# A change to a kernel

A Trainium2 kernel in raw Bass. Each change is traced through the code before it is run; then its result is given, and at the end why.

## The inputs

The reference program's inputs, by name, type and shape:

~~~text
x: float32 [32, 128, 128]
ctx_1024: float32 [32, 128, 128]
mask_BxS2_ff0: float32 [32, 128]
g_xattn: float32 [1]
g_ffn: float32 [1]
L0_xattn_wq: float32 [128, 128]
L0_xattn_bq: float32 [128]
L0_xattn_wk: float32 [128, 128]
L0_xattn_bk: float32 [128]
L0_xattn_wv: float32 [128, 128]
L0_xattn_bv: float32 [128]
L0_xattn_wo: float32 [128, 128]
L0_xattn_bo: float32 [128]
L0_ffn_gate_w: float32 [128, 8]
L0_ffn_w1: float32 [8, 128, 512]
L0_ffn_w3: float32 [8, 128, 512]
L0_ffn_w2: float32 [8, 512, 128]
~~~

## The kernel

This version passes the check below. Parts that the changes do not touch are left out, as marked.

~~~python
from contextlib import ExitStack
import numpy as np
import concourse.bass as bass
from concourse import mybir
P = 128
F32 = mybir.dt.float32
BF16 = mybir.dt.bfloat16
I32 = mybir.dt.int32
U32 = mybir.dt.uint32
ALU = mybir.AluOpType
ACT = mybir.ActivationFunctionType
AX = mybir.AxisListType
# ... lines 13 to 17 left out
def build(nc, x, ctx_in, mask_in, g_xattn, g_ffn, wq, bq, wk, bk, wv, bv, wo, bo, gate_w, w1, w3, w2, out):
    B, S, D = x.shape
    E, _, F = w1.shape
    assert S == P and D == P
    DK = D // H
    T = B * S
    GB = 4
    NG = B // GB
    GT = GB * S
    FC = F // P
    SCALE = float(1.0 / np.sqrt(DK))
# ... lines 29 to 35 left out
    assert WINDOW == QUART and 2 * GLOBAL == QUART and ROWS_K + PARTS <= WIN_AT[1] and ROWS_X <= P
# ... lines 37 to 41 left out
    NT = 2 * T // P + E - 1
    CAP = T + P
    XW = D + 2
    X_IDX, X_GATE = D, D + 1
    XE = D + E + 1
    X_MEAN = XE - 1
# ... lines 48 to 54 stand in the diff
    with ExitStack() as stack:
        def sb(name, shape, dt=F32):
            return stack.enter_context(nc.sbuf_tensor(name, shape, dt))
        def sem(name):
            return stack.enter_context(nc.semaphore(name))
# ... lines 60 to 66 left out
        stats = sb_early("stats", [P, B, 6])
        mv = sb_early("mv", [P, B, 2])
        rstd = sb_early("rstd", [P, B])
        std_x = sb_early("std_x", [P, B])
        shift = sb_early("shift", [P, B])
        cg = sb_early("cg", [P, 2, GB, D])
        xn = sb_early("xn", [P, 2, GB, D])
        xnT = sb_early("xnT", [P, 2, GT])
        ctxT = sb_early("ctxT", [P, 2, GT])
        qkf = sb_early("qkf", [P, 2, 2, GT])
        early.close()
# ... lines 78 to 84 stand in the diff
        tile_e = sb("tile_e", [P, NT], I32)
# ... lines 86 to 91 stand in the diff
        parts = w_sb_all[:].bitcast(BF16).rearrange("p g (n t) -> p g n t", t=GT)
        ident = sb("ident", [P, P])
# ... lines 94 to 102 left out
        iota_t = sb("iota_t", [P, NT])
        ones_s = sb("ones_s", [P, 2 * E])
# ... lines 105 to 110 stand in the diff
        wo_x = sb("wo_x", [P, XE])
        bo_x = sb("bo_x", [P, XE])
        gate_c = sb("gate_c", [P, E + 1])
        minus_mean = sb("minus_mean", [P, P])
        w_by_dim = {n: sb(f"w_by_dim_{n}", [P, D]) for n in ("q", "k")}
# ... lines 116 to 119 left out
        bv_row = sb("bv_row", [P, D])
        oT = sb("oT", [P, 2 * P])
        gates = sb("gates", [P, 2])
        tg = sb("tg", [P, 2])
        mrow = sb("mrow", [B, S])
# ... lines 125 to 130 stand in the diff
        rsplit = sb("rsplit", [P, 2, P // H, H])
        upper = rsplit[:].bitcast(BF16).rearrange("p u a (h w) -> p u a h w", w=2)
# ... lines 133 to 140 left out
        small_loaded = sem("small_loaded")
        WEIGHTS = 4
# ... lines 143 to 148 stand in the diff
        gates_ready = sem("gates_ready")
        xn_written = sem("xn_written")
# ... lines 151 to 157 left out
        split1 = sem("split1")
        parts_ready = sem("parts_ready")
# ... lines 160 to 186 left out
        def ctx_at(g):
# ... lines 188 to 190 left out
            return pT[:].rearrange("p h s -> p (h s)")[:, (slot - 2) * GT:(slot - 1) * GT]\
                .rearrange("p (b d) -> p b d", d=D)
# ... lines 193 to 207 left out
        def ps_qk(g, u):
            if isinstance(g, int) and g == NG - 1:
                return ps2[:, 0:2]
            return ps2[:, 2:4] if u == 0 else ps1
        def part(g, n):
            return parts[:, g, n:2 * PARTS - n:2 * PARTS - 1 - 2 * n]
        def project_sync(sp):
            x_v = x.rearrange("b s d -> s b d")
            def load_x(i):
                n = B // XCH
# ... lines 218 to 249 left out
        def window_rows(pool):
# ... lines 251 to 275 left out
            pool.affine_select(out=span, in_=span, compare_op=ALU.is_ge, fill=0.0, base=-QUART,
                               pattern=[[0, QUART]], channel_multiplier=1).then_inc(win_ready, 1)
# ... lines 278 to 283 stand in the diff
            for m in (ident, ident_b):
                pool.affine_select(out=m[:], in_=m[:], compare_op=ALU.not_equal, fill=1.0, base=0,
                                   pattern=[[-1, P]], channel_multiplier=1).then_inc(ident_ready, 1)
            window_rows(pool)
            pool.memset(minus_mean[:], -1.0 / D).then_inc(mean_ready, 1)
            pool.memset(gate_c[:, E:E + 1], -1.0 / D).then_inc(mean_ready, 1)
            pool.wait_ge(proj_loaded, 16 * PROJ)
            for n, scale in (("q", SCALE), ("k", 1.0)):
                pool.tensor_scalar(w_by_dim[n][:].rearrange("p (d h) -> p d h", h=H),
                                   w_sb[n][:].rearrange("p (h d) -> p d h", d=DK), scale, 0.0, ALU.mult, ALU.add)\
                    .then_inc(by_dim_ready, 1)
            pool.memset(va[:, :, :, DK:VW], 1.0)
# ... lines 296 to 303 left out
            def last_part(g):
                pool.wait_ge(split1, g * 2 + 2)
                pool.tensor_tensor(part(g, 2), qkf[:, g % 2], part(g, 1), ALU.subtract).then_inc(parts_ready, 1)
            pool.memset(wmask[:], 0.0).then_inc(pool_step, 1)
            pool.memset(tri[:], 1.0).then_inc(pool_step, 1)
# ... lines 309 to 314 stand in the diff
            pool.wait_ge(pool_step, 5)
            pool.memset(to_next[:, E - 1:E], -float((E - 1) * EW))
            pool.memset(to_next[:, 2 * E - 1:2 * E], 0.0)
            pool.memset(starts[:, 2 * E:2 * E + 1], float(E * CAP))
# ... lines 319 to 328 left out
            for t, pattern, base, mult in ((iota_e, [[1, E]], 0, 0), (cap_e, [[CAP, E]], 0, 0),
                                           (iota_t, [[1, NT]], 0, 0), (idx_f, [[0, 2], [S, GB]], 0, 1)):
                pool.iota(t[:], pattern, base=base, channel_multiplier=mult, allow_small_or_imprecise_dtypes=True)
            for g in range(NG - 2):
                if g == 1:
# ... lines 334 to 342 stand in the diff
                .then_inc(proj_loaded, 16)
            def std(i):
                n = B // XCH
                act.wait_ge(var_ready, i + 1)
                nc.scalar.activation(std_x[:, i * n:(i + 1) * n], mv[:, i * n:(i + 1) * n, 1], ACT.Sqrt)\
                    .then_inc(std_ready, 1)
            act.dma_start(wo_x[:, 0:D], wo).then_inc(router_loaded, 16)
            act.dma_start(bo_x[:, 0:D], bo.partition_broadcast(P)).then_inc(router_loaded, 16)
# ... lines 351 to 358 left out
            def copy_turned(g, u):
                act.wait_ge(ctx_turned, g + 1)
                nc.scalar.copy(ctxT[:, u], ps2[:, 1]).then_inc(turned_copied, 1)
                act.wait_ge(xn_turned, g + 1)
                nc.scalar.copy(xnT[:, u], ps2[:, 0]).then_inc(turned_copied, 1)
# ... lines 364 to 369 left out
            def normalise(g, u):
                act.wait_ge(shift_ready, g // 2 + 1)
                if g >= 2:
                    act.wait_ge(xn_turned, g - 1)
                for j in range(GB):
                    b = g * GB + j
                    nc.scalar.activation(xn[:, u, j], xs[:, b], ACT.Identity, bias=shift[:, b:b + 1],
                                         scale=rstd[:, b:b + 1]).then_inc(xn_written, 1)
            normalise(0, 0)
            normalise(1, 1)
# ... lines 380 to 383 left out
            nc.scalar.copy(gate_c[:, 0:E], psy[:, 0:E]).then_inc(router_ready, 1)
            nc.scalar.copy(oT[:], psy[:, P:3 * P]).then_inc(router_ready, 1)
            copy_turned(1, 1)
            normalise(2, 0)
# ... lines 388 to 392 left out
            normalise(3, 1)
# ... lines 394 to 396 left out
            normalise(4, 0)
# ... lines 398 to 400 left out
            for g in range(3, NG - 2):
                copy_turned(g + 1, (g + 1) % 2)
                normalise(g + 2, g % 2)
# ... lines 404 to 406 left out
        def project_vector(dve):
            def statistics(i):
                n = B // XCH
# ... lines 410 to 416 left out
                nc.vector.tensor_scalar(mv[:, i * n:(i + 1) * n, 1], mv[:, i * n:(i + 1) * n, 1], EPS, None,
                                        ALU.add).then_inc(var_ready, 1)
            def invert(i):
                n = B // XCH
# ... lines 421 to 436 left out
            def bias_v(g):
                dve.wait_ge(v_done, g + 1)
                nc.vector.tensor_tensor(
# ... lines 440 to 442 left out
                    ALU.add).then_inc(v_copied, 1)
            def split(g, u):
# ... lines 445 to 454 left out
                nc.vector.tensor_copy(part(g, 1), qkf[:, u]).then_inc(split1, 1)
# ... lines 456 to 475 left out
        def project_tensor(pe):
            def turn(g, u, between=None):
# ... lines 478 to 489 left out
            def project(g, u):
# ... lines 491 to 496 left out
                if not (isinstance(g, int) and g == 0):
# ... lines 498 to 502 left out
            def turn_router():
                pe.wait_ge(router_loaded, 16 * ROUTER)
                pe.wait_ge(mean_ready, 2)
                nc.tensor.matmul(psy[:, 0:E], ident[:], gate_sb[:], start=True, stop=False)
                nc.tensor.matmul(psy[:, 0:E], minus_mean[:], gate_sb[:], start=False, stop=True)
                nc.tensor.transpose(psy[:, P:2 * P], wo_x[:, 0:D], ident[:])
                nc.tensor.transpose(psy[:, 2 * P:3 * P], bo_x[:, 0:D], ident[:]).then_inc(router_turned, 1)
            def project_gates(g, u):
                pe.wait_ge(router_ready, 2)
                if not (isinstance(g, int) and g == 0):
# ... lines 513 to 518 left out
            turn(0, 0, turn_router)
            turn(1, 1)
            pe.wait_ge(proj_loaded, 16 * PROJ)
            pe.wait_ge(by_dim_ready, 2)
            for g in range(NG - 2):
                project(g, g % 2)
                project_gates(g, g % 2)
                turn(g + 2, g % 2)
# ... lines 527 to 531 left out
        squares = sb("squares", [P, D])
# ... lines 533 to 543 left out
        ed = sb("ed", [P, GB])
        ed1 = sb("ed1", [P, GB])
# ... lines 546 to 567 left out
        res_done = sem("res_done")
# ... lines 569 to 572 left out
        xr_ready = sem("xr_ready")
        xr_copied = sem("xr_copied")
        choice_step = sem("choice_step")
# ... lines 576 to 581 stand in the diff
        oh_summed = sem("oh_summed")
        gates_written = sem("gates_written")
        pos_ready = sem("pos_ready")
        rows_ready = sem("rows_ready")
        scattered = [sem(f"scattered{u}") for u in range(2)]
        AHEAD = 3
        UNROLL = 2 * GB
        LOOPS = B // UNROLL - 2
# ... lines 590 to 595 left out
        class At:
            def __init__(self, it, c):
# ... lines 598 to 603 left out
                self.turn = it * (UNROLL // GB // 2) + c // GB // 2
                self.known = isinstance(it, int)
            def plus(self, n):
                return At(self.it, self.c + n)
            def exists(self):
                return not self.known or 0 <= self.b < B
            def is_past(self, n):
                return not self.known or self.b >= n
        def batches(eng, step):
            for c in range(UNROLL):
                step(At(0, c))
            with eng.Fori(1, 1 + LOOPS) as it:
                for c in range(UNROLL):
                    step(At(it, c))
            for c in range(UNROLL):
                step(At(B // UNROLL - 1, c))
        class Group:
            def __init__(self, at, less):
# ... lines 622 to 624 left out
                self.known = at.known
            def exists(self):
                return not self.known or 0 <= self.g < NG
            def is_past(self, n):
                return not self.known or self.g >= n
        def route(at, phase):
            g = Group(at, 1)
            return g if at.j == phase and g.exists() else None
        def stand_alone(eng):
            eng.sem_inc(wait_passed[eng is nc.gpsimd], 1)
        AFTER = At(B // UNROLL - 1, UNROLL)
        LAST = Group(AFTER, 1)
        LATE = 18
        COUNTED = B - 2 * GB
        BEGUN = NG - 2
        PLANNING = tuple(COUNTED + n for n in range(1, 5))
        def begin_sums(sp, groups, n):
            sp.wait_ge(res_done, groups.stop * GB)
# ... lines 643 to 645 left out
        def attend_sync(sp):
            def load_weights(e, n):
# ... lines 648 to 655 left out
                else:
                    to = w_sb_all[:, e, 2 * F:].rearrange("p (c d) -> p c d", d=D)
# ... lines 658 to 680 left out
        def attend_tensor(pe, project_group, project_gates):
# ... lines 682 to 685 left out
            def score_max(at, banks=range(NB)):
                col = at.j * S
                if at.j % 2 == 0 and 0 in banks:
                    pe.wait_ge(qk_loaded[at.u][at.j // 2], at.turn * (16 * LOADS) + 16 * LOADS)
# ... lines 690 to 698 left out
            def turn_max(at):
                pe.wait_ge(npart_ready, at.b + 1)
                if at.is_past(3) and (r := route(at.plus(-3), 2)):
                    pe.wait_ge(rank_taken, r.g + 1)
                if at.known and at.b == COUNTED + 3:
# ... lines 704 to 706 left out
                if at.is_past(4):
                    pe.wait_ge(res_done, at.b - 3)
                elif at.known and at.b == 0:
                    pe.wait_ge(router_ready, 4)
                nc.tensor.transpose(ps_np, rsplit[:, at.c % 2].rearrange("p a h -> p (a h)"), ident[:])\
# ... lines 712 to 738 left out
            def turn_values(at):
                pe.wait_ge(oT_ready, at.b + 1)
                for n in range(2):
                    ins = nc.tensor.transpose(psm[:, n * P:(n + 1) * P], oT[:, n * P:(n + 1) * P], ident[:])
                ins.then_inc(o_turned, 1)
            def turn_attn(at):
                pe.wait_ge(attn_ready, at.b + 1)
                if at.is_past(1):
                    pe.wait_ge(res_done, at.b)
                if at.plus(3).exists():
                    pe.wait_ge(npT_ready, at.b + 4)
                nc.tensor.transpose(ps_aT, attn[:].rearrange("p h d -> p (h d)"), ident[:]).then_inc(attn_turned, 1)
            def project(at, before=None):
                pe.wait_ge(attnT_ready, at.b + 1)
                if before:
                    before()
# ... lines 755 to 767 left out
                pe.wait_ge(oh_summed, groups + 1)
                nc.tensor.matmul(ps_l[:, 0:E], ones_b[:], oh_sum[:], start=True, stop=True).then_inc(counted, 1)
# ... lines 770 to 778 stand in the diff
                    pe.wait_ge(rank_taken, NG - 1)
                    pe.wait_ge(res_done, B)
                    ranks(LAST)
                elif t == 9:
                    pe.wait_ge(rank_taken, NG)
                    count(NG)
            def step(at):
                last, ahead = at.plus(-1), at.plus(AHEAD)
                if at.exists():
                    score(at)
                if at.is_past(1) and last.exists():
                    turn_values(last)
                if ahead.exists():
# ... lines 792 to 797 stand in the diff
                    score_max(ahead, range(2, 3))
                if at.is_past(1) and last.exists():
                    turn_attn(last)
# ... lines 801 to 804 left out
                if at.is_past(1) and last.exists():
                    if (r := route(at, 2)):
                        project(last, lambda: ranks(r))
                    elif at.known and at.b == COUNTED:
                        project(last, lambda: count(EARLY))
                    else:
                        project(last)
# ... lines 812 to 828 left out
            return after, late
        def attend_scalar(act, first_part):
            def copy_max(at):
# ... lines 832 to 834 left out
                nc.scalar.copy(npT[:, at.c % 2], ps_np_upper[0:PARTS * H]).then_inc(npT_ready, 1)
# ... lines 836 to 846 left out
            def copy_values(at):
                act.wait_ge(pv_done, at.b + 1)
                nc.scalar.copy(oT[:], psm[:, 0:2 * P]).then_inc(oT_ready, 1)
            def copy_attn(at):
                act.wait_ge(attn_turned, at.b + 1)
                nc.scalar.copy(attnT[:], ps_aT).then_inc(attnT_ready, 1)
            def norm_rows(r, half):
                act.wait_ge(r_pool, r.g * 3 + 3)
                for j in range(half * (GB // 2), (half + 1) * (GB // 2)):
                    nc.scalar.activation(xr[:, r.u, 0, j, 0:D], xs[:, r.g * GB + j], ACT.Identity,
                                         bias=shift2[:, j:j + 1], scale=rstd2[:, j:j + 1]).then_inc(xr_ready, 1)
            def copy_choice(r):
                act.wait_ge(xr_ready, (r.g + 1) * GB)
                nc.scalar.copy(xr[:, r.u, 1, :, 0:D], xr[:, r.u, 0, :, 0:D]).then_inc(xr_copied, 1)
            def square(at):
                if at.is_past(1):
                    act.wait_ge(squared, at.b)
                act.wait_ge(res_done, at.b + 1)
                nc.scalar.activation(squares[:], xs[:, at.b], ACT.Square, bias=xs_all[:, at.b, X_MEAN:XE],
                                     accum_out=var2[:, at.u, at.j:at.j + 1]).then_inc(squared, 1)
            def odds(r):
                act.wait_ge(gap_ready, r.g + 1)
                nc.scalar.activation(ed[:], ed[:], ACT.Exp).then_inc(odds_ready, 1)
            def step(at):
                last, ahead = at.plus(-1), at.plus(AHEAD)
                if at.is_past(1) and last.exists():
                    copy_values(last)
# ... lines 874 to 876 left out
                if (r := route(at, 3)):
                    odds(r)
# ... lines 879 to 884 stand in the diff
                    norm_rows(r, 0)
                if (r := route(at, 3)):
                    norm_rows(r, 1)
                    copy_choice(r)
                if at.is_past(2):
# ... lines 890 to 908 stand in the diff
            nc.scalar.copy(wo_x[:, D:XE], psy[:, 0:E + 1]).then_inc(router_ready, 1)
            nc.scalar.copy(bo_x[:, D:XE], psy[:, P:P + E + 1]).then_inc(router_ready, 1)
# ... lines 911 to 914 left out
            return after, late
        def attend_vector(dve, bias_v, split, take_gates):
# ... lines 917 to 924 left out
            def residual(at):
# ... lines 926 to 928 left out
                nc.vector.scalar_tensor_tensor(out=xs_all[:, at.b], in0=ps_y, scalar=tg[:, 0:1], in1=xs_all[:, at.b],
                                               op0=ALU.mult, op1=ALU.add).then_inc(res_done, 1)
# ... lines 931 to 942 left out
            def normalise(at):
                dve.wait_ge(o_turned, at.b + 1)
                nc.vector.reciprocal(rden[:], ps_on[:, :, DK]).then_inc(rden_ready, 1)
                dve.wait_ge(rden_ready, at.b + 1)
                nc.vector.tensor_tensor(attn[:], ps_on[:, :, 0:DK], rden[:].unsqueeze(2).to_broadcast([P, H, DK]),
                                        ALU.mult).then_inc(attn_ready, 1)
            gbe = [P, GB, E]
            kgbe = [P, 2, GB, E]
            def choose(r, part):
                before = r.g * (2 * GB + 3)
                if part == 0:
                    nc.vector.tensor_copy(lg[:], xs_all[:, bass.ds(r.g * GB, GB), D:D + E]).then_inc(choice_step, 1)
                    dve.wait_ge(choice_step, before + 1)
# ... lines 956 to 958 left out
                elif part == 1:
                    dve.wait_ge(choice_step, before + GB + 1)
# ... lines 961 to 965 left out
                    nc.vector.tensor_tensor(ed[:], top[:, :, 1], top[:, :, 0], ALU.subtract).then_inc(choice_step, 1)
                else:
                    dve.wait_ge(choice_step, before + 2 * GB + 2)
# ... lines 969 to 971 left out
                    dve.wait_ge(choice_step, before + 2 * GB + 3)
                    nc.vector.tensor_tensor(ohb[:], oh[:, 0], oh[:, 1], ALU.add).then_inc(oh_ready, 1)
            def scale_gap(r):
                dve.wait_ge(r_pool, r.g * 3 + 2)
                nc.vector.tensor_tensor(ed[:], ed[:], rstd2[:], ALU.mult).then_inc(gap_ready, 1)
            def take_ranks(r):
                dve.wait_ge(ranked, r.g + 1)
                nc.vector.tensor_tensor(rank[:], ps_l.rearrange("p (b e) -> p b e", e=E),
                                        cap_e[:].unsqueeze(1).to_broadcast(gbe), ALU.add).then_inc(rank_taken, 1)
                dve.wait_ge(rank_taken, r.g + 1)
            def places(r, part):
                if part == 0:
                    nc.vector.tensor_tensor(tmp[:], oh[:], rank[:].unsqueeze(1).to_broadcast(kgbe), ALU.mult)
                    nc.vector.tensor_reduce(new_oh[:], ohb[:].rearrange("p b e -> p e b"), AX.X, ALU.add)\
                        .then_inc(place_step, 1)
                elif part == 1:
                    dve.wait_ge(place_step, r.g * 4 + 1)
                    nc.vector.tensor_reduce(posf[:], tmp[:], AX.X, ALU.add).then_inc(place_step, 1)
                    nc.vector.tensor_tensor(oh_sum[:], oh_sum[:], new_oh[:], ALU.add).then_inc(oh_summed, 1)
                else:
                    dve.wait_ge(odds_ready, r.g + 1)
                    nc.vector.tensor_scalar(ed1[:], ed[:], 1.0, None, ALU.add).then_inc(place_step, 1)
                    dve.wait_ge(place_step, r.g * 4 + 3)
                    nc.vector.reciprocal(ed1[:], ed1[:]).then_inc(place_step, 1)
            def step(at):
# ... lines 997 to 1010 stand in the diff
                    if part == 2:
                        split_max(ahead if ahead.exists() else None, out)
                        if (r := route(at, 2)):
                            take_ranks(r)
                            scale_gap(r)
                        if at.known and at.b == COUNTED:
                            dve.wait_ge(counted, 1)
                            nc.vector.tensor_copy(cnt[:], ps_l[:, 0:E]).then_inc(count_taken, 1)
                    if chosen:
                        choose(chosen, part)
                    if placed:
                        places(placed, part)
                if at.known and at.b in PLANNING:
                    plan_sure(dve, PLANNING.index(at.b))
            def after(part):
                if part == 0:
                    normalise(AFTER.plus(-1))
# ... lines 1028 to 1040 stand in the diff
            split(NG - 2, 0)
            bias_v(NG - 2)
            take_gates(NG - 2)
# ... lines 1044 to 1054 left out
            return after, late
        def attend_gpsimd(pool, last_part):
            def add_bias(g):
                rows = xs_all[:, bass.ds(g * GB, GB)]
                pool.tensor_tensor(rows, rows, bo_x[:].unsqueeze(1).to_broadcast([P, GB, XE]), ALU.add)\
                    .then_inc(bias_added, 1)
            def copy_v(at):
# ... lines 1062 to 1064 left out
                pool.tensor_copy(vst[:, at.c % 2].rearrange("p i (s w) -> p (i s) w", w=VS)[:, :, 0:VW],
                                 va[:, at.b]).then_inc(vst_ready, 1)
            def route_std(r):
                pool.wait_ge(squared, (r.g + 1) * GB)
                stand_alone(pool)
                pool.tensor_scalar(rstd2[:], var2[:, r.u], 1.0 / D, EPS, ALU.mult, ALU.add).then_inc(r_pool, 1)
                pool.wait_ge(r_pool, r.g * 3 + 1)
                pool.tensor_tensor(rstd2[:], rstd2[:], minus_half[:], ALU.pow).then_inc(r_pool, 1)
# ... lines 1073 to 1075 left out
            def route_tokens(r):
                pool.tensor_copy(xr_u[:, r.u, :, :, X_IDX], idx_f[:]).then_inc(rows_ready, 1)
                pool.wait_ge(rows_ready, r.g * 2 + 1)
                stand_alone(pool)
# ... lines 1080 to 1087 stand in the diff
                    .then_inc(gates_written, 1)
                pool.wait_ge(gates_written, r.g * 2 + 1)
                stand_alone(pool)
                pool.tensor_tensor(xr[:, r.u, 1, :, X_GATE], xr[:, r.u, 0, :, X_GATE], ed[:], ALU.mult)\
                    .then_inc(gates_written, 1)
            def scatter(r, rows):
# ... lines 1094 to 1098 left out
                for n in rows:
                    j, k = n // 2, n % 2
                    pool.indirect_dma_start(
                        out=rows_d, out_offset=bass.IndirectOffsetOnAxis(ap=pos[:, r.u, k, j:j + 1], axis=0),
                        in_=xr[:, r.u, k, j], in_offset=None).then_inc(scattered[r.u], 16)
# ... lines 1104 to 1109 left out
            def step(at):
                sent = Group(at, 2)
                if at.plus(1).exists():
                    copy_v(at.plus(1))
                if at.known and at.b + 1 < NG:
                    add_bias(at.b + 1)
                if (r := route(at, 2)):
                    route_std(r)
                    route_tokens(r)
                if at.known and at.b == 2:
                    padding_rows()
                if sent.exists():
                    if at.j == 0:
                        place_rows(sent)
                    scatter(sent, (range(0, 2), range(2, 5), range(5, 7), range(7, 8))[at.j])
                if at.j == 3 and sent.exists() and (not at.known or sent.g + 2 < NG):
                    pool.wait_ge(scattered[sent.u], sent.half * (2 * GB * 16) + 2 * GB * 16)
# ... lines 1127 to 1133 left out
            pool.tensor_scalar(bo_x[:], bo_x[:], tg[:, 0:1], 0.0, ALU.mult, ALU.add).then_inc(pool_step, 1)
            pool.wait_ge(pool_step, 9)
            add_bias(0)
            def late(t):
                n = t - (LATE - 2 * GB)
                if t < GB:
# ... lines 1140 to 1145 stand in the diff
                place_rows(Group(AFTER, 2))
                scatter(Group(AFTER, 2), range(GB))
                route_std(LAST)
                route_tokens(LAST)
            batches(pool, step)
            return after, late
# ... lines 1152 to 1163 left out
        assert SURE < NT and (NT - SURE) * 2 * E <= GT * H // 4
# ... lines 1165 to 1175 left out
        def tiles_of(dve, rounding):
            plan_then(dve, nc.vector.tensor_scalar(cnt_f[:], cnt[:], float(rounding), None, ALU.add))
# ... lines 1178 to 1180 left out
        def run_ends(dve, n):
            plan_then(dve, nc.vector.tensor_tensor_scan(run_end[:, 0:n], ones_s[:, 0:n], runs[:, 0:n], 0.0,
                                                        ALU.mult, ALU.add))
            plan_then(dve, nc.vector.scalar_tensor_tensor(out=jump[:, 0:n], in0=runs[:, 0:n], scalar=-float(P),
                                                          in1=starts[:, 1:n + 1], op0=ALU.mult, op1=ALU.add))
            plan_then(dve, nc.vector.tensor_tensor(jump[:, 0:n], jump[:, 0:n], starts[:, 0:n], ALU.subtract))
        def place_tiles(dve, lo, hi, n, part):
            shape = [P, hi - lo, n]
            is_past, by = (t[:, 0:(hi - lo) * n].rearrange("p (t n) -> p t n", n=n) for t in (past, past_by))
            if part == 0:
# ... lines 1191 to 1194 left out
            elif part == 1:
                plan_then(dve, nc.vector.tensor_reduce(tile_ef[:, lo:hi], by, AX.X, ALU.add))
# ... lines 1197 to 1200 left out
                plan_then(dve, nc.vector.tensor_scalar(stays[:, at:hi], stays[:, at:hi], -16.0, 16.0,
                                                       ALU.mult, ALU.add))
                plan_then(dve, nc.vector.tensor_copy(behind[:, at:hi], stays[:, at:hi]))
            elif part == 2:
                plan_then(dve, nc.vector.tensor_tensor(by, is_past, jump[:, 0:n].unsqueeze(1).to_broadcast(shape),
                                                       ALU.mult))
            else:
                plan_then(dve, nc.vector.tensor_reduce(tile_f[:, lo:hi], by, AX.X, ALU.add))
                plan_then(dve, nc.vector.scalar_tensor_tensor(out=tile_f[:, lo:hi], in0=iota_t[:, lo:hi],
                                                              scalar=float(P), in1=tile_f[:, lo:hi],
                                                              op0=ALU.mult, op1=ALU.add))
                nc.vector.tensor_copy(tile_r[:, lo:hi], tile_f[:, lo:hi]).then_inc(planned, 1)
                dve.wait_ge(planned, 1 if lo == 0 else 2)
        def plan_sure(dve, part):
            if part == 0:
                dve.wait_ge(count_taken, 1)
                tiles_of(dve, 0)
            elif part == 1:
                plan_then(dve, nc.vector.tensor_copy(runs[:, 0:E], nt_f[:]))
                plan_then(dve, nc.vector.tensor_copy(starts[:, 0:E], cap_e[:]))
                plan_then(dve, nc.vector.scalar_tensor_tensor(out=starts[:, E:2 * E], in0=nt_f[:], scalar=float(P),
                                                              in1=cap_e[:], op0=ALU.mult, op1=ALU.add))
                run_ends(dve, E)
            else:
                dve.wait_ge(scored, (B - GB) * NB)
                for n in range(2 * part - 4, 2 * part - 2):
                    place_tiles(dve, 0, SURE, E, n)
        def plan_rest(dve, part):
            if part == 0:
                dve.wait_ge(counted, 2)
                plan_then(dve, nc.vector.tensor_copy(cnt[:], ps_l[:, 0:E]))
                plan_then(dve, nc.vector.tensor_tensor(end_f[:], cnt[:], cap_e[:], ALU.add))
                nc.vector.tensor_copy(end_i[:], end_f[:]).then_inc(end_ready, 1)
            elif part == 1:
                tiles_of(dve, P - 1)
            elif part == 2:
                plan_then(dve, nc.vector.tensor_tensor(runs[:, E:2 * E], nt_f[:], runs[:, 0:E], ALU.subtract))
                run_ends(dve, 2 * E)
            elif part <= 6:
                place_tiles(dve, SURE, NT, 2 * E, part - 3)
# ... lines 1241 to 1250 left out
        xg_u = xg[:].bitcast(U32)
# ... lines 1252 to 1255 left out
        xg_loaded = [sem(f"xg_loaded{u}") for u in range(RING)]
        xg_turned = sem("xg_turned")
        xgT_ready = sem("xgT_ready")
        gate_done = sem("gate_done")
        up_done = sem("up_done")
        w13_ready = sem("w13_ready")
        silu_done = sem("silu_done")
# ... lines 1263 to 1275 stand in the diff
                for c in range(lo, lo + RING):
                    step(it * RING + c, c % RING, it + c // RING)
            for t in range(lo + turns * RING, hi):
                step(t, t % RING, t // RING)
        def expert(eng, t):
# ... lines 1281 to 1287 stand in the diff
                w_sb_all[:].rearrange("p e f -> p (e f)")[:, bass.ds(expert(dve, t), 2 * F)])\
                .then_inc(w13_ready, 1)
        def experts_sync(sp):
# ... lines 1291 to 1297 stand in the diff
                sp.wait_ge(scattered[u], len(range(u, EARLY, 2)) * (2 * GB * 16))
            for t in range(RING):
                load(t, t, 0)
            begin_sums(sp, range(BEGUN, NG), 1)
            tiles(sp, load, RING, SURE)
            plan_sync(sp)
            tiles(sp, load, SURE, NT)
# ... lines 1305 to 1307 left out
        def copy_out(eng, half):
            rows = out.rearrange("b s d -> (b s) d")
            at = slice(half * (T // 2), (half + 1) * (T // 2))
# ... lines 1311 to 1322 stand in the diff
                for n, (bank, done) in enumerate(((ps_a, gate_done), (ps_b, up_done))):
                    for c in range(FC):
                        ins = nc.tensor.matmul(bank[u % 2][:, c * P:(c + 1) * P], w13[:, u % 2, n, c * P:(c + 1) * P],
                                               xgT[:], start=True, stop=True)
                    ins.then_inc(done, 1)
            def down(t, u, at):
                pe.wait_ge(hid_ready, t + 1)
                pe.wait_ge(yt_ready, t + 1)
                for c in range(FC):
                    ins = nc.tensor.matmul(ps_d, hidT[:, u % 2, c * P:(c + 1) * P],
                                           w_sb_all[:].rearrange("p e f -> p (e f)")[:, bass.ds(at + 2 * F + c * D, D)],
                                           start=(c == 0), stop=(c == FC - 1))
                ins.then_inc(down_done, 1)
            def step(t, u, turn):
# ... lines 1337 to 1358 stand in the diff
            tiles(pe, step, LATE, NT - 1)
            before, own = expert(pe, NT - 2), expert(pe, NT - 1)
# ... lines 1361 to 1393 stand in the diff
            step(NT - 1, (NT - 1) % RING, (NT - 1) // RING)
            scale_out(NT - 1, (NT - 1) % RING, (NT - 1) // RING)
            wait_sent(act)
            copy_out(act, 1)
        def experts_vector(dve, after, late):
            def gated(t, u, turn):
# ... lines 1400 to 1403 left out
            def step(t, u, turn):
                gated(t, u, turn)
                copy_weights(dve, t + 2, u)
            after(0)
            gated(0, 0, 0)
            copy_weights(dve, 2, 0)
            after(1)
            late(0)
            for t in range(1, LATE):
                step(t, t % RING, t // RING)
                late(t)
            tiles(dve, step, LATE, NT - 2)
            for t in range(NT - 2, NT):
# ... lines 1417 to 1435 stand in the diff
            pool.wait_ge(sum_begun[1], 16 * (NG - BEGUN))
            for t in range(LATE):
                send(t, t % RING, t // RING)
                late(t)
            pool.wait_ge(planned, 2)
            tiles(pool, send, LATE, NT)
            wait_sent(pool)
        with nc.Block() as block:
# ... lines 1444 to 1449 left out
            def _(pe):
                last_groups = project_tensor(pe)
                after, late = attend_tensor(pe, *last_groups)
                experts_tensor(pe, after, late)
            @block.scalar
            def _(act):
                last_groups = project_scalar(act)
                after, late = attend_scalar(act, last_groups)
                experts_scalar(act, after, late)
            @block.vector
            def _(dve):
                last_groups = project_vector(dve)
                after, late = attend_vector(dve, *last_groups)
                experts_vector(dve, after, late)
            @block.gpsimd
            def _(pool):
                last_groups = project_gpsimd(pool)
                after, late = attend_gpsimd(pool, last_groups)
                experts_gpsimd(pool, after, late)
# ... lines 1469 to 1471 left out
def kernel(**inputs):
# ... lines 1473 to 1476 left out
    for name in _INS:
        a = np.ascontiguousarray(inputs[name])
# ... lines 1479 to 1485 left out
~~~

## The check

Each version is built for the chip and then run in the instruction-level simulator with its race detector on. The run must end, and the outputs must be finite and agree with the reference within bounds. A version can fail by a data race, a semaphore race, a deadlock, NaN or inf, wrong values, a read of memory that it has not written, or a refusal by the build. The simulator fills memory that was never written with NaN and refuses most reads of bytes that still belong to an earlier tile.

## Change 1, to the kernel above

~~~diff
--- before.py
+++ after.py
@@ -48,7 +48,7 @@
     EARLY = NG - 3
     SURE = -((E * (P - 1) - 2 * EARLY * GT) // P)
     RING = 12
-    YRING = 4
+    SENDS = 4
     mask_d = nc.dram_tensor("mask_parts_scratch", (PARTS, T), BF16, kind="Internal").ap()
     rows_d = nc.dram_tensor("expert_rows_scratch", (E * CAP + E * P, XW), F32, kind="Internal").ap()
     z_d = nc.dram_tensor("sums_scratch", (T + 2 * E * P, D), F32, kind="Internal").ap()
@@ -78,7 +78,6 @@
         fill = sb("fill", [P, 2 * E, XW])
         xr = sb("xr", [P, 2, 2, GB, XW])
         xg = sb("xg", [P, RING, XW])
-        yt = sb("yt", [P, YRING, D])
         xgT = sb("xgT", [P, P])
         tile_f = sb("tile_f", [P, NT])
         tile_ef = sb("tile_ef", [P, NT])
@@ -86,6 +85,7 @@
         stays = sb("stays", [P, NT])
         behind = sb("behind", [P, NT], I32)
         tile_r = sb("tile_r", [P, NT], I32)
+        sb("rest_of_early", [P, SENDS, D])
         assert E == NG and 2 * PARTS * GT * 2 == (2 * F + FC * D) * 4
         EW = 2 * F + FC * D
         w_sb_all = sb("w_all", [P, E, EW])
@@ -105,6 +105,9 @@
         to_next = sb("to_next", [P, 2 * E])
         starts = sb("starts", [P, 2 * E + 1])
         minus_half = sb("minus_half", [P, GB])
+        euler = sb("euler", [P, GB])
+        minus_one = sb("minus_one", [P, GB])
+        warm = sb("warm", [P, 2])
         xs_all = sb("xs", [P, B, XE])
         xs = xs_all[:, :, 0:D]
         w_sb = {n: sb(f"w_{n}", [P, D]) for n in ("q", "k", "v")}
@@ -125,6 +128,7 @@
         mres = sb("mres", [B, S])
         mpart = sb("mpart", [B, PARTS, S], BF16)
         va = sb("va", [P, B, H, VW])
+        yt = va[:].rearrange("p b h w -> p (b h w)")[:, 0:RING * D].rearrange("p (u d) -> p u d", d=D)
         qs = [sb(f"qs{u}", [P, H, GT], BF16) for u in range(2)]
         ks = [sb(f"ks{u}", [P, H, GT], BF16) for u in range(2)]
         pT = sb("pT", [P, H, S])
@@ -143,6 +147,7 @@
         w_loaded = [sem(f"w_loaded{u}") for u in range(WEIGHTS)]
         ctx_loaded = [sem(f"ctx_loaded{g}") for g in range(NG)]
         ident_ready = sem("ident_ready")
+        warm_ready = sem("warm_ready")
         pool_step = sem("pool_step")
         var_ready = sem("var_ready")
         std_ready = sem("std_ready")
@@ -278,6 +283,7 @@
             for n, value in enumerate((1.0, -1.0)):
                 pool.memset(signs[:, n], value).then_inc(win_ready, 1)
         def project_gpsimd(pool):
+            pool.memset(warm[:, 0:1], 1.0).then_inc(warm_ready, 1)
             pool.memset(ident[:], 0.0).then_inc(pool_step, 1)
             pool.memset(ident_b[:], 0.0).then_inc(pool_step, 1)
             pool.wait_ge(pool_step, 2)
@@ -309,6 +315,8 @@
             pool.memset(ones_b[:], 1.0)
             pool.memset(ones_s[:], 1.0)
             pool.memset(minus_half[:], -0.5)
+            pool.memset(euler[:], float(np.e))
+            pool.memset(minus_one[:], -1.0)
             pool.memset(to_next[:], float(EW)).then_inc(pool_step, 1)
             pool.memset(rsplit[:], 0.0)
             pool.memset(oh_sum[:], 0.0)
@@ -334,9 +342,13 @@
                     pool.memset(vst[:], 0.0).then_inc(vst_zeroed, 1)
                 last_part(g)
             return last_part
+        def load_table(act, function):
+            act.wait_ge(warm_ready, 1)
+            nc.scalar.activation(warm[:, 1:2], warm[:, 0:1], function)
         def project_scalar(act):
             for n, src in (("q", wq), ("k", wk), ("v", wv)):
                 act.dma_start(w_sb[n][:], src).then_inc(proj_loaded, 16)
+            load_table(act, ACT.Sqrt)
             act.dma_start(bq_col[:], bq.rearrange("(h d a) -> d h a", d=DK, a=1), allow_slow_non_contiguous=True)\
                 .then_inc(proj_loaded, 16)
             act.dma_start(bk_col[:], bk.rearrange("(h d a) -> d h a", d=DK, a=1), allow_slow_non_contiguous=True)\
@@ -576,6 +588,7 @@
         place_step = sem("place_step")
         gap_ready = sem("gap_ready")
         odds_ready = sem("odds_ready")
+        last_step = sem("last_step")
         oh_ready = sem("oh_ready")
         ranked = sem("ranked")
         rank_taken = sem("rank_taken")
@@ -770,9 +783,9 @@
             def after(part):
                 if part == 0:
                     turn_values(AFTER.plus(-1))
-                elif part == 2:
+                elif part == 1:
                     turn_attn(AFTER.plus(-1))
-                elif part == 3:
+                else:
                     project(AFTER.plus(-1))
             def late(t):
                 if t == 5:
@@ -792,6 +805,8 @@
                     score_max(ahead, range(0, 2))
                 if at.plus(2).exists():
                     turn_max(at.plus(2))
+                if at.known and at.b == B - 1:
+                    turn_rows(pe, 0, 0, 0)
                 if at.exists():
                     values(at, 0)
                 if ahead.exists():
@@ -879,6 +894,10 @@
                 if at.plus(2).exists():
                     copy_max(at.plus(2))
                     load_max(at.plus(2))
+                if at.known and at.b == B - 1:
+                    copy_rows(act, 0)
+                    copy_attn(last)
+                    return
                 if at.is_past(1) and last.exists():
                     copy_attn(last)
                 if (r := route(at, 2)):
@@ -890,19 +909,23 @@
                     square(at.plus(-2))
             def after(part):
                 if part == 0:
+                    load_table(act, ACT.Silu)
                     copy_values(AFTER.plus(-1))
-                    square(AFTER.plus(-2))
+                elif part == 1:
+                    norm_rows(route(AFTER.plus(-1), 3), 1)
+                    copy_choice(route(AFTER.plus(-1), 3))
                 else:
                     copy_attn(AFTER.plus(-1))
             def late(t):
                 if t == 1:
+                    square(AFTER.plus(-3))
+                    square(AFTER.plus(-2))
+                elif t == 2:
                     square(AFTER.plus(-1))
                 elif t in (3, 4):
                     norm_rows(LAST, t - 3)
                 elif t == 5:
                     copy_choice(LAST)
-                elif t == 7:
-                    odds(LAST)
             first_part(NG - 2, 0)
             first_part(NG - 1, 1)
             act.wait_ge(router_turned, 2)
@@ -997,14 +1020,15 @@
                 last, ahead = at.plus(-1), at.plus(AHEAD)
                 out = last if at.is_past(1) and last.exists() else None
                 chosen, placed = route(at, 1), route(at, 3)
-                if out:
-                    normalise(out)
                 if at.known and at.b == B - 1:
                     for loaded in w_loaded:
                         dve.wait_ge(loaded, 16 * 3 * E // WEIGHTS)
                     dve.wait_ge(scored, (B - GB) * NB)
-                    for t in range(2):
-                        copy_weights(dve, t, t)
+                    copy_weights(dve, 0, 0)
+                if out:
+                    normalise(out)
+                if at.known and at.b == B - 1:
+                    copy_weights(dve, 1, 1)
                 for part, banks in enumerate((range(0, 1), range(1, 3), range(3, NB))):
                     if ahead.exists():
                         take_max(ahead, banks)
@@ -1028,13 +1052,15 @@
                 else:
                     residual(AFTER.plus(-1))
             def late(t):
+                if t == 2:
+                    dve.wait_ge(res_done, B)
                 if 2 <= t <= 4:
                     choose(LAST, t - 2)
                 elif t == 6:
                     take_ranks(LAST)
                     scale_gap(LAST)
                 elif t == 8:
-                    for part in range(3):
+                    for part in range(2):
                         places(LAST, part)
                 elif t >= 10:
                     plan_rest(dve, t - 10)
@@ -1080,8 +1106,16 @@
                 pool.tensor_scalar(idx_f[:], idx_f[:], float(GT), 0.0, ALU.add, ALU.add).then_inc(rows_ready, 1)
                 pool.wait_ge(rows_ready, r.g * 2 + 2)
                 stand_alone(pool)
+            def last_odds():
+                pool.wait_ge(gap_ready, NG)
+                pool.tensor_tensor(ed[:], euler[:], ed[:], ALU.pow).then_inc(last_step, 1)
+                pool.wait_ge(last_step, 1)
+                pool.tensor_scalar(ed1[:], ed[:], 1.0, 0.0, ALU.add, ALU.add).then_inc(last_step, 1)
+                pool.wait_ge(last_step, 2)
+                pool.tensor_tensor(ed1[:], ed1[:], minus_one[:], ALU.pow).then_inc(last_step, 1)
+                pool.wait_ge(last_step, 3)
             def place_rows(r):
-                pool.wait_ge(place_step, r.g * 4 + 4)
+                pool.wait_ge(place_step, r.g * 4 + (2 if r is LAST else 4))
                 stand_alone(pool)
                 pool.tensor_copy(pos[:, r.u], posf[:]).then_inc(pos_ready, 1)
                 pool.tensor_scalar(xr[:, r.u, 0, :, X_GATE], ed1[:], tg[:, 1:2], 0.0, ALU.mult, ALU.add)\
@@ -1140,6 +1174,7 @@
                     scatter(Group(AFTER, 2), (GB + t,))
                 if n >= 0:
                     if n == 0:
+                        last_odds()
                         place_rows(LAST)
                     scatter(LAST, (n,))
             def after():
@@ -1263,13 +1298,13 @@
         hid_ready = sem("hid_ready")
         down_done = sem("down_done")
         yt_ready = sem("yt_ready")
-        sent = [sem(f"sent{u}") for u in range(YRING)]
+        sent = [sem(f"sent{u}") for u in range(SENDS)]
         out_stored = sem("out_stored")
         ps_a, ps_b = (ps2[:, 0], ps2[:, 2]), (ps2[:, 1], ps2[:, 3])
         def ps_x(t):
             return ps1[:, 0, P:2 * P] if isinstance(t, int) and t < 2 else psm[:, 0:P]
         ps_d = ps1[:, 0, 0:D]
-        assert RING % YRING == 0 and YRING % 2 == 0 and NT > 2 * RING
+        assert RING % SENDS == 0 and RING % 2 == 0 and NT > 2 * RING
         def tiles(eng, step, lo, hi):
             turns = (hi - lo) // RING
             with eng.Fori(0, turns) as it:
@@ -1281,7 +1316,7 @@
             return eng.value_load(tile_e[0:1, t:t + 1] if isinstance(t, int) else tile_e[0:1, bass.ds(t, 1)],
                                   min_val=0, max_val=(E - 1) * EW)
         def sent_before(u, turn):
-            return turn * (RING // YRING) + u // YRING
+            return turn * (RING // SENDS) + u // SENDS
         def copy_weights(dve, t, u):
             nc.vector.tensor_copy(
                 w13[:, u % 2].rearrange("p n f -> p (n f)"),
@@ -1291,7 +1326,7 @@
             def load(t, u, turn):
                 row = sp.value_load(tile_r[0:1, bass.ds(t, 1)], min_val=0, max_val=E * CAP + (E - 1) * P)
                 if not (isinstance(t, int) and t < RING):
-                    sp.wait_ge(sent[u % YRING], sent_before(u, turn - 1) * 16 + 16)
+                    sp.wait_ge(sent[u % SENDS], sent_before(u, turn - 1) * 16 + 16)
                 sp.dma_start(xg[:, u], rows_d[bass.ds(row, P)]).then_inc(xg_loaded[u], 16)
             sp.wait_ge(planned, 1)
             for u in range(2):
@@ -1311,12 +1346,12 @@
             eng.dma_start(rows[at].rearrange("(p r) d -> p (r d)", p=P), z_d[at].rearrange("(p r) d -> p (r d)", p=P))\
                 .then_inc(out_stored, 16)
         def wait_sent(eng):
-            for u in range(YRING):
-                eng.wait_ge(sent[u], 16 * len(range(u, NT, YRING)))
+            for u in range(SENDS):
+                eng.wait_ge(sent[u], 16 * len(range(u, NT, SENDS)))
+        def turn_rows(pe, t, u, turn):
+            pe.wait_ge(xg_loaded[u], turn * 16 + 16)
+            nc.tensor.transpose(ps_x(t), xg[:, u, 0:D], ident[:]).then_inc(xg_turned, 1)
         def experts_tensor(pe, after, late):
-            def turn_rows(t, u, turn):
-                pe.wait_ge(xg_loaded[u], turn * 16 + 16)
-                nc.tensor.transpose(ps_x(t), xg[:, u, 0:D], ident[:]).then_inc(xg_turned, 1)
             def up(t, u):
                 pe.wait_ge(xgT_ready, t + 1)
                 pe.wait_ge(w13_ready, t + 1)
@@ -1337,22 +1372,20 @@
                 before = expert(pe, t - 1)
                 up(t, u)
                 c = u + 1
-                turn_rows(t + 1, c % RING, turn + c // RING)
+                turn_rows(pe, t + 1, c % RING, turn + c // RING)
                 down(t - 1, u - 1, before)
             for loaded in w_loaded:
                 pe.wait_ge(loaded, 16 * 3 * E // WEIGHTS)
             pe.wait_ge(planned, 1)
             pe.wait_ge(exp_done, 2 * B)
-            turn_rows(0, 0, 0)
             up(0, 0)
+            turn_rows(pe, 1, 1, 0)
             after(0)
-            turn_rows(1, 1, 0)
+            up(1, 1)
             after(1)
-            up(1, 1)
+            turn_rows(pe, 2, 2, 0)
+            down(0, 0, expert(pe, 0))
             after(2)
-            turn_rows(2, 2, 0)
-            down(0, 0, expert(pe, 0))
-            after(3)
             for t in range(2, LATE):
                 step(t, t % RING, t // RING)
                 late(t)
@@ -1361,33 +1394,36 @@
             up(NT - 1, (NT - 1) % RING)
             down(NT - 2, (NT - 2) % RING, before)
             down(NT - 1, (NT - 1) % RING, own)
+        def copy_rows(act, t):
+            act.wait_ge(xg_turned, t + 1)
+            nc.scalar.copy(xgT[:], ps_x(t)).then_inc(xgT_ready, 1)
         def experts_scalar(act, after, late):
-            def copy_rows(t):
-                act.wait_ge(xg_turned, t + 1)
-                nc.scalar.copy(xgT[:], ps_x(t)).then_inc(xgT_ready, 1)
             def gate(t, u):
                 act.wait_ge(gate_done, t + 1)
                 nc.scalar.activation(act_s[:, u % 2], ps_a[u % 2], ACT.Silu).then_inc(silu_done, 1)
             def scale_out(t, u, turn):
                 act.wait_ge(down_done, t + 1)
-                if not (isinstance(t, int) and t < YRING):
-                    act.wait_ge(sent[u % YRING], sent_before(u, turn) * 16)
-                nc.scalar.activation(yt[:, u % YRING], ps_d, ACT.Copy, scale=xg[:, u, X_GATE:X_GATE + 1])\
+                if not (isinstance(t, int) and t < RING):
+                    act.wait_ge(sent[u % SENDS], sent_before(u, turn - 1) * 16 + 16)
+                nc.scalar.activation(yt[:, u], ps_d, ACT.Copy, scale=xg[:, u, X_GATE:X_GATE + 1])\
                     .then_inc(yt_ready, 1)
             def step(t, u, turn):
                 gate(t, u)
                 if not (isinstance(t, int) and t == NT - 1):
-                    copy_rows(t + 1)
+                    copy_rows(act, t + 1)
                 if not (isinstance(t, int) and t == 0):
                     scale_out(t - 1, (u - 1) % RING, turn + (u - 1) // RING)
             act.sem_inc(yt_ready, 1)
-            copy_rows(0)
             after(0)
-            copy_rows(1)
             gate(0, 0)
+            copy_rows(act, 1)
             after(1)
-            late(0)
-            for t in range(1, LATE):
+            gate(1, 1)
+            after(2)
+            copy_rows(act, 2)
+            scale_out(0, 0, 0)
+            late(1)
+            for t in range(2, LATE):
                 step(t, t % RING, t // RING)
                 late(t)
             tiles(act, step, LATE, NT - 1)
@@ -1417,19 +1453,21 @@
                 gated(t, t % RING, 0)
         def experts_gpsimd(pool, after, late):
             def send(t, u, turn):
+                if not (isinstance(t, int) and t < SENDS):
+                    pool.wait_ge(sent[u % SENDS], sent_before(u, turn) * 16)
                 if not (isinstance(t, int) and t == 0):
                     extra = pool.value_load(behind[0:1, t:t + 1] if isinstance(t, int) else
                                             behind[0:1, bass.ds(t, 1)], min_val=0, max_val=16)
-                    for d in range(1, YRING):
+                    for d in range(1, SENDS):
                         if not (isinstance(t, int) and t < d):
-                            before = turn * (RING // YRING) + (u - d) // YRING
-                            pool.wait_ge(sent[(u - d) % YRING],
-                                         16 if isinstance(t, int) and t - d < YRING else extra + before * 16)
+                            before = turn * (RING // SENDS) + (u - d) // SENDS
+                            pool.wait_ge(sent[(u - d) % SENDS],
+                                         16 if isinstance(t, int) and t - d < SENDS else extra + before * 16)
                 pool.wait_ge(yt_ready, t + 2)
                 stand_alone(pool)
                 pool.indirect_dma_start(
                     out=z_d, out_offset=bass.IndirectOffsetOnAxis(ap=xg_u[:, u, X_IDX:X_IDX + 1], axis=0),
-                    in_=yt[:, u % YRING], in_offset=None, compute_op=ALU.add).then_inc(sent[u % YRING], 16)
+                    in_=yt[:, u], in_offset=None, compute_op=ALU.add).then_inc(sent[u % SENDS], 16)
             after()
             pool.wait_ge(planned, 1)
             pool.wait_ge(sum_begun[0], 16 * BEGUN)
~~~

### Trace

1. Hunks in order:
   - `YRING` becomes `SENDS` (4). `yt` leaves the early arena, and a filler `rest_of_early` of the same [P, 4, D] comes in ahead of `w_all`. `yt` becomes a 12-slot view of `va`.
   - `euler`, `minus_one`, `warm`, `warm_ready` and `last_step` are new.
   - `load_table` runs dummy Sqrt and Silu activations on ScalarE.
   - PE `after` is renumbered. `turn_rows(0)` moves into attention step B-1.
   - ACT step B-1 does `copy_rows(act, 0)`, `copy_attn(last)`, then returns. The skipped work moves to `after` and `late`.
   - DVE copies weights 0 before `normalise(out)`. It adds a `res_done` wait at t == 2 and drops `places` part 2 for LAST.
   - Pool gains `last_odds`, and `place_rows` waits for +2 on LAST.
   - The `sent` waits and the start of the expert phase are reordered.

2. Arena and `yt`. The filler has the same size as the removed tile, so `w_all` starts where it did; `xgT` to `tile_r` move down 2 KiB. They are first written at planning time or at step B-1, long after the projections of the last groups. The view takes 12·128 = 1536 words of B·H·VW. VW exceeds DK (`va[:, :, :, DK:VW]`), so each batch holds over 128 words, and B is at least 24 from `LOOPS`; it fits. New tiles add 40 bytes of data per partition; the total cannot be formed.

3. Is `va` still read when `yt` is first written? Its last reader is Pool `copy_v(B-1)`, which increments `vst_ready`. `scale_out(0)` waits `down_done` 1, and `down(0)` follows `values(B-1)` on PE. The `vst_ready` wait inside `values` is left out, but its matmuls consume `vst`. MATMULs complete in program order, so `down_done` covers it.

4. Slot reuse. For t < 12 `scale_out` has no wait, and each of the 12 slots is fresh. For t = 12 (u 0, turn 1) the wait is `sent_before(0, 0) * 16 + 16` = 16, send 0. For t = 17 (u 5) it is 1·16+16 = 32 on `sent[1]`: sends 1 and 5, and send 5 used slot 5. Correct.

5. Can two sends share a `sent` semaphore in flight, which the Trainium skill's DMA page warns against? The ACT wait that prevented it is gone. The new Pool wait `sent_before(u, turn) * 16` gives 16 at t = 4 (send 0), and 48 at t = 12 (sends 0, 4, 8). Each send therefore follows the full landing of the last one on its semaphore. The `d` loop at u = 0, d = 1 gives `turn*3 - 1`, the sends on `sent[3]` ahead of send t-1; right. SP's `load` wait also holds.

6. `turn_rows(0)` writes `ps1[:, 0, P:2P]` at step B-1, before values(B-1). Does `ps1` hold scores then? The bank lines are left out. `ps_qk` diverts group NG-1 from `ps1`, and `score_max` goes in pieces 0-1, 2, 3, which fits `ps1` as the max banks. That is suggestive, not proof. If so, `turn_max(B-1)` at step B-3 waited `npart_ready` B, so DVE had taken every max. If `ps1` held the live scores this would be a race; the printed lines do not show it.

7. Does PE block on `xg_loaded[0]` at B-1? SP needs `planned` 1, and `PLANNING` ends at B-4. It needs scatters of groups up to NG-4, sent in batches B-8 to B-5. The weights were already awaited by DVE at B-1 before the change. Nothing printed on SP before this load needs step B-1. No cycle is seen.

8. PE and ACT order.
   - PE: up(0), turn 1, turn_values, up(1), turn_attn, turn 2, down(0), project.
   - ACT: copy_values, gate 0, copy 1, norm_rows/copy_choice for NG-2, gate 1, copy_attn, copy 2, scale_out(0).

   up(0) needs `xgT_ready` 1 (ACT step B-1) and `w13_ready` 1 (DVE step B-1). `copy_rows(1)` waits `xg_turned` 2, issued after up(0), so all reads of the single `xgT` are complete. up(1) waits `xgT_ready` 2, and thus `ps1[:, 0]` has been read before down(0) writes that bank. Turn 2 writes `psm` after turn_attn, which waited `attn_ready` B, so `normalise` is done with `ps_on`. down(0) needs `hid_ready` 1 from `gated(0)`, which DVE runs after `normalise(B-1)`; turn_values precedes it on PE. All advance.

9. ACT's early return. Skipped: `norm_rows(r, 1)` and `copy_choice` for NG-2, and square(B-3). The first two reappear in `after(1)` by `route(AFTER.plus(-1), 3)`. Squares B-3 and B-2 are in `late(1)`, B-1 in `late(2)`. `late(0)` had no case. Is `rstd2` overwritten before the moved `norm_rows`? Pool's `route_std(LAST)` waits `squared` = B, met only at `late(2)`, later on ACT.

10. Does that later `squared` = B starve Pool, whose sends come after it? ACT reaches `late(2)` through scale_out(0) and (1), which wait on no send. PE step 2 needs `w13_ready` 3 and `yt_ready` 2; both exist. res_done B comes from DVE `after(1)` after project, which follows down(0). No loop.

11. LAST odds. `places` parts 0 and 1 raise `place_step` twice: 4(NG-1)+2, the new wait. Part 2 is gone, so nothing on DVE writes `ed1` afterwards. Pool waits `gap_ready` NG before `euler ** ed` in place; the +1 and `** -1` follow with `last_step` 1, 2, 3 between. The result is e^gap and 1/(1+e^gap), with positive bases. SBUF operands are all [P, GB], and Pool already runs `pow`. `place_rows(NG-2)` read `ed` and `ed1` earlier on Pool. DVE's rewrite of `ed` at t = 3 keeps its old place.

12. `warm[:, 0:1]` is memset before `warm_ready`, which `load_table` waits for. `warm[:, 1:2]` is written twice on ScalarE only and never read; between the two writes ScalarE waits on `squared`, which its own activations after the first write raise. `turn_rows` and `copy_rows` are names in `build`, bound before the block runs.

13. DVE at B-1: `copy_weights(0)` waits for weights and scores, and then `normalise` runs. These waits existed at that step already. The added `res_done` B at t = 2 is met by DVE's own `after(1)`.

14. Every traced place closes. The riskiest new access is the early `turn_rows(0)` into `ps1`; the line closing it is `turn_max`'s `npart_ready` wait, given that `ps1` holds the max scores. The `yt` over `va` overlay comes next, closed by `down_done`. Forecast: the version should pass, with remaining doubt in the unseen bank map and SP lines.

Verdict before the run: it passes the check (chance of passing: 77 in 100).

### Result

The version passed the check. It also gave the right result on a Trainium2 chip.

## Why change 1 passed

A near version failed with a data race:

~~~text
RaceCondition: Single-core race (core 0)
WRITE(qkf) without proper synchronization with prior op READ(w_all) that updates qk_loaded00 to 16, but this WRITE only waited on qk_loaded00 >= 0. The prior op is SDMA packets on HWDGE queue of SP (qSPDynamicHW) engines 0,1,2,3,4,5,6,7 (#27 on engine 0).
Prior Instruction I-87 :  SP DMACopy wait:S[parts_ready]>=1 out=[dt.bfloat16@qs0_set+270336:[[8192, 8], [512, 16], [1, 256]]] in=[dt.bfloat16@w_all_set:[[24576, 128], [1, 1], [1, 256]]] queue=qSPDynamicHW mode=Copy oob_is_err=True cce_op=AluOpType.bypass single_packet=False ant_dge_precooked=False  update:S[qk_loaded00]+=16
[cut]
~~~

From that version to this one:

~~~diff
--- before.py
+++ after.py
@@ -86,4 +86,5 @@
         behind = sb("behind", [P, NT], I32)
         tile_r = sb("tile_r", [P, NT], I32)
+        sb("rest_of_early", [P, SENDS, D])
         assert E == NG and 2 * PARTS * GT * 2 == (2 * F + FC * D) * 4
         EW = 2 * F + FC * D
@@ -1052,4 +1053,6 @@
                     residual(AFTER.plus(-1))
             def late(t):
+                if t == 2:
+                    dve.wait_ge(res_done, B)
                 if 2 <= t <= 4:
                     choose(LAST, t - 2)
~~~

Riskiest place: the address of `w_all`. The early tiles end with `qkf`, and after `early.close()` later tiles take their bytes again. The old `yt`, `[P, YRING, D]`, was one of them. Turning `yt` into a view of `va` removes 4·128·4 = 2048 bytes per partition ahead of `w_all`. `sb("rest_of_early", [P, SENDS, D])` puts back exactly 2048, so `w_all` starts where it did. In the kernel before the change, `yt` itself gave this protection.

The near version lacks the filler. Its message names WRITE(qkf) against an SP DMA that reads `w_all` from its first bytes: 256 bf16 elements, 512 bytes, inside the 2048 that slid down. During projection `w_all` holds `parts`, the bf16 pieces on their way to `qs0`, while `qkf` is still being written. The write waited only on qk_loaded00 >= 0, so nothing orders it after that DMA. The names in the message fix the pair; the exact bytes shared, and that no other early tile matters, are likely, since the arena lines are left out. The rule, that a write to bytes which an earlier DMA of another tile reads must be ordered after that DMA, comes from the message.

The `res_done` wait at `t == 2` does not enter this message; what its absence alone does was not run.

The trace in hindsight. The forecast was right. Step 2 decided it: "The filler has the same size as the removed tile, so `w_all` starts where it did", recounted as 2048 bytes for both. It did not say what the address protects, `parts` being read while `qkf` is live, and step 14 put the main risk elsewhere, in `turn_rows(0)` and the `va` overlay.

Recounted: 40 bytes of new tiles, waits of 16 and 32 in step 4, 16 and 48 in step 5, and 4(NG-1)+2 in step 11.

Step 6 (bank map), step 3 (`vst_ready` wait), step 7 (SP lines) and step 8's placing of `ps_on` in `psm` rested on left-out lines. The pass settles them for the simulator, and the right result on the chip agrees.

To carry over. When a tile is moved out of a run of tiles that reuses a closed arena's bytes, recount the start of every later tile in bytes, and check whether one that is used early now reaches back over an arena tile that is still live.
